# A change to a kernel

A Trainium2 kernel in Tile for eight cores. Each change is traced through the code before it is run; then its result is given, and at the end why.

## The inputs

From the reference program:

~~~python
kernel_name = 'mk_xattn_ffn_d1_seqx_r8_02c0a2'
~~~

The reference program's inputs, by name, type and shape, before any split over the cores:

~~~text
x: bfloat16 [4, 256, 128]
ctx_512: bfloat16 [4, 64, 64]
L0_xattn_Wk: bfloat16 [128, 128]
L0_xattn_bk: bfloat16 [128]
L0_xattn_Wq: bfloat16 [128, 128]
L0_xattn_bq: bfloat16 [128]
L0_xattn_Wv: bfloat16 [128, 128]
L0_xattn_bv: bfloat16 [128]
L0_xattn_Wck: bfloat16 [64, 128]
L0_xattn_bck: bfloat16 [128]
L0_xattn_Wcq: bfloat16 [128, 128]
L0_xattn_bcq: bfloat16 [128]
L0_xattn_Wcv: bfloat16 [64, 128]
L0_xattn_bcv: bfloat16 [128]
L0_xattn_Wp: bfloat16 [128, 128]
L0_xattn_bp: bfloat16 [128]
L0_ffn_Wr: bfloat16 [128, 32]
L0_ffn_br: bfloat16 [32]
L0_ffn_Wg_s: bfloat16 [128, 64]
L0_ffn_bg_s: bfloat16 [64]
L0_ffn_Wu_s: bfloat16 [128, 64]
L0_ffn_bu_s: bfloat16 [64]
L0_ffn_Wd_s: bfloat16 [64, 128]
L0_ffn_bd_s: bfloat16 [128]
L0_ffn_Wg: bfloat16 [32, 128, 64]
L0_ffn_bg: bfloat16 [32, 64]
L0_ffn_Wu: bfloat16 [32, 128, 64]
L0_ffn_bu: bfloat16 [32, 64]
L0_ffn_Wd: bfloat16 [32, 64, 128]
L0_ffn_bd: bfloat16 [32, 128]
~~~

## The kernel

This version passes the check below.

~~~python
import ml_dtypes
import numpy as np
from concourse import bass, mybir
from concourse.libnrt import PhysicalAddress, get_dma_mask_from_physical
from concourse.replica_groups import logical_to_physical_core_id
ACT = mybir.ActivationFunctionType
ALU = mybir.AluOpType
AX = mybir.AxisListType
BF = mybir.dt.bfloat16
F32 = mybir.dt.float32
NE = 8
EPS = 1e-5
P_ = "L0_xattn_"
F_ = "L0_ffn_"
def input_shard_spec():
    batch = ("core_a", "core_b")
    return {"x": (batch, None, None), "ctx_512": (batch, None, None)}
def parity_table():
    t = np.zeros((8, 128, 384), np.float32)
    for r in range(8):
        a = r % 2
        t[r, :, 0:128] = np.eye(128) * (1 - a)
        t[r, :, 128:256] = np.eye(128) * a
        row, q = np.arange(128)[:, None], np.arange(64)[None, :]
        pp, other = 32 * (row // 64) + row % 32, row // 32 % 2
        m = pp <= q - other * (1 - a)
        t[r, :, 256:320] = m
        t[r, :, 320:384] = np.roll(m, 64, axis=0)
    return t.astype(ml_dtypes.bfloat16)
def static_table():
    t = np.zeros((128, 132), np.float32)
    t[:, 0:128] = np.eye(128)
    for hh in range(4):
        t[:, 128 + hh] = (np.arange(128) % 32) // 8 == hh
    return t.astype(ml_dtypes.bfloat16)
def kernel(tc, ins, outs):
    nc = tc.nc
    PE, V, A, G, SP = nc.tensor, nc.vector, nc.scalar, nc.gpsimd, nc.sync
    out = outs[0]
    ptab = nc.inline_tensor(parity_table(), name="ptab")
    stab = nc.inline_tensor(static_table(), name="stab")
    X, F = (lambda n: ins[P_ + n]), (lambda n: ins[F_ + n])
    with (
        tc.sbuf_pool(name="w", bufs=1) as wp,
        tc.psum_pool(name="ps", bufs=1) as ps,
        tc.manual_schedule(),
    ):
        def sb(shape, name, dt=BF):
            return wp.tile(shape, dt, name=name)
        def pt(bank, shape, name, dt=F32):
            return ps.tile(shape, dt, name=name, offset=2048 * bank)
        def load(eng, src, shape, name):
            t = sb(shape, name)
            eng.dma_start(out=t[:], in_=src)
            return t
        def mm(o, l, r, start=True, stop=True, **kw):
            return PE.matmul(o, lhsT=l, rhs=r, start=start, stop=stop, **kw)
        def acc(o, l, r, start=False):
            mm(o, l, r, start, True, skip_group_check=True)
        ones = sb([128, 128], "ones")
        V.memset(ones[:], 1.0)
        ctx = sb([128, 128], "ctx")
        V.memset(ctx[:], 0.0)
        rows = sb([128, 1312], "rows")
        V.memset(rows[:, 0:512], 0.0)
        V.memset(rows[:, 512:1312], 0.0)
        wc2 = sb([128, 2, 128], "wc2")
        V.memset(wc2[64:128], 0.0)
        wgu = sb([128, 2, 128], "wgu")
        V.memset(wgu[:, :, 64:128], 0.0)
        wds = sb([128, 128], "wds")
        V.memset(wds[64:128], 0.0)
        x_sb = load(SP, ins["x"][0].rearrange("(p a) c -> p a c", a=2), [128, 2, 128], "x_sb")
        A.preload_act_table_set("abs_reciprocal_sqrt_and_small")
        pid = A.partition_id()
        ct = load(A, ptab[bass.ds(pid, 1), :, :].rearrange("o p f -> p (o f)"), [128, 384], "ct")
        wcq = load(A, X("Wcq")[:, :], [128, 128], "wcq")
        SP.dma_start(out=ctx[0:64, 0:64], in_=ins["ctx_512"][0])
        st = load(SP, stab[:, :], [128, 132], "st")
        wq = load(SP, X("Wq")[:, :], [128, 128], "wq")
        wk = load(SP, X("Wk")[:, :], [128, 128], "wk")
        SP.dma_start(out=wc2[0:64, 0, :], in_=X("Wck")[:, :])
        wv = load(SP, X("Wv")[:, :], [128, 128], "wv")
        SP.dma_start(out=wc2[0:64, 1, :], in_=X("Wcv")[:, :])
        R = {}
        off = 0
        for n, k in [(P_ + "bq", 128), (P_ + "bk", 128), (P_ + "bcq", 128), (P_ + "bck", 128),
                     (P_ + "bv", 128), (P_ + "bcv", 128), (P_ + "bp", 128),
                     (F_ + "bg_s", 128), (F_ + "bu_s", 128), (F_ + "bd_s", 128), (F_ + "br", 32)]:
            R[n] = rows[:, off : off + k]
            off += k
        def load_row(n):
            k = ins[n].shape[0]
            G.dma_start(out=R[n][0:1, 0:k], in_=ins[n].rearrange("(o n) -> o n", o=1))
        for n in ("bq", "bk", "bcq", "bck", "bv", "bcv", "bp"):
            load_row(P_ + n)
        for n in ("br", "bg_s", "bu_s", "bd_s"):
            load_row(F_ + n)
        bd4 = sb([128, 128], "bd4")
        G.dma_start(out=bd4[:], in_=F("bd")[:, :].unsqueeze(1).to_broadcast([32, 4, 128]))
        wg = sb([128, 32, 64], "wg")
        wu = sb([128, 32, 64], "wu")
        def load_half(t, n, e):
            SP.dma_start(out=t[:, e : e + 16, :], in_=F(n)[e : e + 16].rearrange("e c i -> c e i"))
        load_half(wg, "Wg", 0)
        bgu = sb([128, 8, 16], "bgu")
        V.memset(bgu[:, 2:8], 0.0)
        for z, n in enumerate(("bg", "bu")):
            SP.dma_start(out=bgu[:, z, :], in_=F(n).rearrange("e i -> (e i)").rearrange("(p k) -> p k", k=16))
        load_half(wg, "Wg", 16)
        wpj = load(SP, X("Wp")[:, :], [128, 128], "wpj")
        wr = load(SP, F("Wr")[:, :], [128, 32], "wr")
        load_half(wu, "Wu", 0)
        SP.dma_start(out=wgu[:, 0, 0:64], in_=F("Wg_s")[:, :])
        SP.dma_start(out=wgu[:, 1, 0:64], in_=F("Wu_s")[:, :])
        SP.dma_start(out=wds[0:64, :], in_=F("Wd_s")[:, :])
        load_half(wu, "Wu", 16)
        wd = load(SP, F("Wd").rearrange("e i c -> (e i) c").rearrange("(p k) c -> p k c", k=16), [128, 16, 128], "wd")
        every = sb([128, 8, 128], "every")
        G.memset(every[:], 0.0)
        G.tensor_scalar(bd4[:], bd4[:], 0.25, None, op0=ALU.mult)
        ident = st[:, 0:128]
        hm = st[:, 128:132]
        S0, S1 = ct[:, 0:128], ct[:, 128:256]
        mask = ct[:, 256:384].rearrange("p (s q) -> p s q", s=2)
        epst = sb([128, 1], "epst", F32)
        V.memset(epst[:], EPS)
        P = sb([128, 16, 4, 64], "P")
        Pc = sb([128, 16, 64], "Pc")
        va = sb([128, 2, 16, 9], "va")
        vca = sb([128, 8, 2, 9], "vca")
        V.memset(va[:, :, :, 8:9], 1.0)
        V.memset(vca[:], 0.0)
        V.memset(vca[0:64, :, 0, 8:9], 1.0)
        V.memset(vca[64:128, :, 1, 8:9], 1.0)
        V.memset(P[:, 0:8, 2, :], 0.0)
        st6 = sb([128, 2, 6], "st6", F32)
        mv = sb([128, 2, 2], "mv", F32)
        for a in range(2):
            V.bn_stats(st6[:, a, :], x_sb[:, a, :])
        for a in range(2):
            V.bn_aggr(mv[:, a, :], st6[:, a, :])
        rstd = sb([128, 2], "rstd", F32)
        A.activation(rstd[:], mv[:, :, 1], ACT.Abs_reciprocal_sqrt, bias=epst[:])
        A.preload_act_table_set("exp_and_others")
        xc = sb([128, 2, 128], "xc")
        for a in range(2):
            V.tensor_scalar(xc[:, a, :], x_sb[:, a, :], mv[:, a, 0:1], None, op0=ALU.subtract)
        sume = sb([128, 1], "sume", F32)
        V.memset(sume[:], 2e-9 / 32)
        xn = sb([128, 2, 128], "xn")
        for a in range(2):
            V.tensor_scalar(xn[:, a, :], xc[:, a, :], rstd[:, a : a + 1], None, op0=ALU.mult)
        def warm(t, n, k, fresh=False):
            for i in range(n):
                acc(t[:, 512 - k : 512], ones[:], ones[:, 0:1].to_broadcast([128, k]), fresh and i == 0)
        w0 = pt(3, [128, 512], "w0")
        warm(w0, 6, 512, True)
        ctp = pt(5, [128, 128], "ctp", BF)
        PE.transpose(ctp[:], ctx[:], ident)
        ctxT = sb([128, 2, 64], "ctxT")
        A.copy(ctxT[:], ctp[:, 0:64].unsqueeze(1).to_broadcast([128, 2, 64]))
        hmf = sb([128, 1], "hmf", F32)
        V.tensor_copy(hmf[:], hm[:, 3:4])
        qp = pt(0, [128, 128], "qp")
        qp2 = pt(2, [128, 128], "qp2")
        kp = [pt(1, [128, 2, 2, 32], "kp0"), pt(4, [128, 2, 2, 32], "kp1")]
        mm(qp[:], R[P_ + "bq"], ones[:], True, False)
        mm(qp2[:], R[P_ + "bq"], ones[:], True, False)
        xop = pt(6, [128, 128], "xop")
        xhp = pt(7, [128, 128], "xhp")
        mm(xop[:], xn[:, 0, :], S0, True, False)
        mm(xop[:], xn[:, 1, :], S1, False, True)
        mm(xhp[:], xn[:, 0, :], S1, True, False)
        mm(xhp[:], xn[:, 1, :], S0, False, True)
        for j in range(2):
            acc(kp[j][:].rearrange("p a b c -> p (a b c)"), R[P_ + "bk"], ones[:], True)
        xo = sb([128, 128], "xo")
        xh = sb([128, 128], "xh")
        V.tensor_copy(xo[:], xop[:])
        A.copy(xh[:], xhp[:])
        mm(qp[:], wq[:], xo[:], False, True)
        mm(qp2[:], wq[:], xo[:], False, True)
        qcp = pt(6, [128, 128], "qcp")
        for j in range(2):
            for z, x in enumerate((xo, xh)):
                if j == 0:
                    acc(kp[0][:, :, z, :], wk[:], x[:, 0:64])
                else:
                    for hf in range(2):
                        acc(kp[1][:, 1 - hf, z, :], wk[:], x[:, 64 + 32 * hf : 96 + 32 * hf])
        mm(qcp[:], R[P_ + "bcq"], ones[:], True, False)
        mm(qcp[:], wcq[:], xo[:], False, True)
        kcp = pt(7, [128, 64], "kcp")
        mm(kcp[:], R[P_ + "bck"], ones[:, 0:64], True, False)
        mm(kcp[:], wc2[:, 0, :], ctxT[:, 0, :], False, True)
        qbd = sb([128, 4, 128], "qbd")
        V.tensor_tensor(qbd[:, 0:3], qp[:].unsqueeze(1).to_broadcast([128, 3, 128]),
                        hm[:, 0:3].unsqueeze(2).to_broadcast([128, 3, 128]), op=ALU.mult)
        A.activation(qbd[:, 3, :], qp2[:], ACT.Copy, scale=hmf[:])
        kT = sb([128, 256], "kT")
        A.copy(kT[:, 0:128], kp[0][:].rearrange("p a b c -> p (a b c)"))
        V.tensor_copy(kT[:, 128:256], kp[1][:].rearrange("p a b c -> p (a b c)"))
        qcT = sb([128, 128], "qcT")
        A.copy(qcT[:], qcp[:])
        kcbd = sb([128, 4, 64], "kcbd")
        V.tensor_tensor(kcbd[:], kcp[:].unsqueeze(1).to_broadcast([128, 4, 64]),
                        hm.unsqueeze(2).to_broadcast([128, 4, 64]), op=ALU.mult)
        xall = sb([128, 2, 2, 2, 32], "xall")
        for z, x in enumerate((xo, xh)):
            V.tensor_copy(xall[:, 0, :, z, :], x[:, 0:64].rearrange("p (f q) -> p f q", f=2))
            for hf in range(2):
                V.tensor_copy(xall[:, 1, 1 - hf, z, :], x[:, 64 + 32 * hf : 96 + 32 * hf])
        bT = sb([128, 128], "bT")
        V.memset(P[:, 8:16, 2, :], 0.0)
        scale = float(np.float32(1.0 / np.sqrt(8)))
        def rows_of(g):
            return slice(32 * g, 32 * g + 32)
        def banks(tiles, g):
            return tiles[g // 2][:, 512 * (g % 2) : 512 * (g % 2) + 512].rearrange("p (h s q) -> p h s q", h=4, s=2)
        def scores_b(half):
            for g in (2 * half, 2 * half + 1):
                mm(banks(sB, g)[:, :, 0, :], kT[rows_of(g), 0:128], qbd[rows_of(g), :, 64:128])
            for j in range(2):
                for g in (2 * half, 2 * half + 1):
                    mm(banks(sB, g)[:, 2 * j : 2 * j + 2, 1, :],
                       kcbd[rows_of(g), 2 * j : 2 * j + 2, :].rearrange("p a b -> p (a b)"), qcT[rows_of(g), :])
        sA = pt(2, [128, 2, 8, 128], "sA")
        def block_a(g, low, j):
            return sA[:, g // 2, 7 * (g % 2) if low else 2 + 2 * (g % 2) + j, :].rearrange("p (h q) -> p h q", h=4)
        for j in range(2):
            for g in range(4):
                r = rows_of(g)
                mm(block_a(g, False, j), kT[r, 128 * j : 128 * j + 128], qbd[r, :, 64 * j + 32 : 64 * j + 64])
        for j in range(2):
            for g in range(4):
                r = rows_of(g)
                mm(block_a(g, True, j)[64 * j : 64 * j + 64], kT[r, 192 * j : 192 * j + 64], qbd[r, :, 64 * j : 64 * j + 32])
        sB = [pt(0, [128, 1024], "sB0"), pt(2, [128, 1024], "sB1")]
        scores_b(0)
        vp = pt(6, [128, 512], "vp")
        for j in range(2):
            v = vp[:, 128 * j : 128 * j + 128]
            acc(v, ones[:], R[P_ + "bv"], j == 0)
            acc(v, xall[:, j].rearrange("p a b c -> p (a b c)"), wv[:])
        warm(vp, 4, 256)
        vcp = pt(7, [128, 128], "vcp")
        mm(vcp[:], ones[:], R[P_ + "bcv"], True, False)
        mm(vcp[:], ctxT[:].rearrange("p a b -> p (a b)"), wc2[:, 1, :], False, True)
        E = sb([128, 3, 16, 32], "E")
        for half in range(2):
            A.activation(E[:, 0:2, 8 * half : 8 * half + 8, :].rearrange("p s (g h) q -> p g s (h q)", g=2),
                         sA[:, half, 2:6, :].rearrange("p (g s) x -> p g s x", g=2), ACT.Exp, scale=scale)
        A.activation(E[:, 2, :, :].rearrange("p (r g h) q -> p r g (h q)", r=2, g=2), sA[:, :, 0:8:7, :], ACT.Exp, scale=scale)
        def mask_high(half):
            hs = slice(8 * half, 8 * half + 8)
            V.tensor_tensor(P[:, hs, 0:4:3, 32:64], E[:, 0:2, hs, :].rearrange("p s h q -> p h s q"),
                            mask[:, :, 32:64].unsqueeze(1).to_broadcast([128, 8, 2, 32]), op=ALU.mult)
        def mask_low(half):
            hs = slice(8 * half, 8 * half + 8)
            V.tensor_tensor(P[:, hs, 0:4:3, 0:32], E[:, 2, hs, :].unsqueeze(2).to_broadcast([128, 8, 2, 32]),
                            mask[:, :, 0:32].unsqueeze(1).to_broadcast([128, 8, 2, 32]), op=ALU.mult)
        mask_high(0)
        mask_high(1)
        mask_low(0)
        V.tensor_copy(va[:, :, :, 0:8], vp[:, 0:256].rearrange("p (j h d) -> p j h d", j=2, h=16))
        for half in range(2):
            pr = slice(64 * half, 64 * half + 64)
            V.tensor_copy(vca[pr, :, half, 0:8], vcp[pr, :].rearrange("p (j two d) -> p j two d", j=8, two=2)[:, :, half, :])
        mask_low(1)
        scores_b(1)
        def exp_b(half, s):
            sv = sB[half][:].rearrange("p (h s q) -> p h s q", h=8, s=2)
            hs = slice(8 * half, 8 * half + 8)
            A.activation(Pc[:, hs, :] if s else P[:, hs, 1, :], sv[:, :, s, :], ACT.Exp, scale=scale)
        for s, half in ((0, 0), (0, 1), (1, 0), (1, 1)):
            exp_b(half, s)
        fin = sb([128, 128], "fin")
        def sums_in_range(rec):
            t1 = sb([128, 32], "t1")
            t2 = sb([128, 32], "t2")
            cnt = sb([128, 1], "cnt", F32)
            junk = sb([128, 32], "junk", F32)
            r = rec[:].rearrange("p a b -> p (a b)")
            V.tensor_scalar(t1[:], r, 1e-30, None, op0=ALU.is_ge)
            V.scalar_tensor_tensor(t2[:], r, 1e25, t1[:], op0=ALU.is_le, op1=ALU.mult)
            cp = pt(6, [128, 32], "cp")
            mm(cp[:], ones[:], t2[:])
            A.activation(junk[:], cp[:], ACT.Copy, accum_out=cnt[:])
            return cnt
        def attend_and_finish(checked):
            ysf = pt(6, [128, 16, 9], "ysf")
            ycr = pt(5, [128, 16, 9], "ycr")
            x1p = pt(7, [128, 512], "x1p")
            def pv_second(half):
                for h in range(8 * half, 8 * half + 8):
                    acc(ysf[:, h, :], P[:, h, 2:4, :].rearrange("p a b -> p (a b)"), va[:, 1, h, :], h == 0)
            def pv_first(half):
                for h in range(8 * half, 8 * half + 8):
                    acc(ysf[:, h, :], P[:, h, 0:2, :].rearrange("p a b -> p (a b)"), va[:, 0, h, :])
            def pv_cross(half):
                for pr in range(4 * half, 4 * half + 4):
                    acc(ycr[:, 2 * pr : 2 * pr + 2, :].rearrange("p a b -> p (a b)"),
                        Pc[:, 2 * pr : 2 * pr + 2, :].rearrange("p a b -> p (a b)"),
                        vca[:, pr, :, :].rearrange("p a b -> p (a b)"), pr == 0)
            pv_second(0)
            warm(x1p, 1, 256, True)
            pv_first(0)
            acc(x1p[:, 0:128], S0, x_sb[:, 0, :])
            acc(x1p[:, 0:128], S1, x_sb[:, 1, :])
            acc(x1p[:, 0:128], ones[:], R[P_ + "bp"])
            if checked:
                btp = pt(4, [128, 128], "btp")
                mm(btp[:], bgu[:].rearrange("p a b -> p (a b)"), ident)
                V.tensor_copy(bT[:], btp[:])
            warm(x1p, 1, 256)
            pv_second(1)
            pv_first(1)
            warm(x1p, 1, 256)
            pv_cross(0)
            warm(x1p, 1, 256)
            pv_cross(1)
            rec = sb([128, 2, 16], "rec", F32)
            yn = sb([128, 2, 16, 8], "yn")
            for z, y in enumerate((ysf, ycr)):
                V.reciprocal(rec[:, z, :], y[:, :, 8])
                V.tensor_tensor(yn[:, z], y[:, :, 0:8], rec[:, z, :].unsqueeze(2).to_broadcast([128, 16, 8]), op=ALU.mult)
            cnt = unsafe = None
            gp, up = {}, {}
            def bias_one(c, z):
                t = pt(((4, 2, 0, 4), (5, 3, 1, 5))[z][c], [128, 512], "gu"[z] + str(c))
                (gp, up)[z][c] = t
                k = 16 * z + 4 * c
                acc(t[:], bT[:], ident[:, k : k + 4].unsqueeze(2).to_broadcast([128, 4, 128]), True)
            def bias(c):
                bias_one(c, 0)
                bias_one(c, 1)
            bias_one(2, 0)
            ytp = [pt(6, [128, 128], "ytp0", BF), pt(3, [128, 128], "ytp1", BF)]
            PE.transpose(ytp[0][:], yn[:, 0].rearrange("p a b -> p (a b)"), ident)
            yT = sb([128, 2, 128], "yT")
            A.copy(yT[:, 0, :], ytp[0][:])
            A.preload_act_table_set("abs_reciprocal_sqrt_and_small")
            bias_one(2, 1)
            PE.transpose(ytp[1][:], yn[:, 1].rearrange("p a b -> p (a b)"), ident)
            if checked:
                cnt = sums_in_range(rec)
            acc(x1p[:, 0:128], yT[:, 0, :], wpj[:])
            warm(x1p, 1, 256)
            V.tensor_copy(yT[:, 1, :], ytp[1][:])
            acc(x1p[:, 0:128], yT[:, 1, :], wpj[:])
            bias(0)
            bias(1)
            s6 = sb([128, 6], "s6", F32)
            mv2 = sb([128, 2], "mv2", F32)
            V.bn_stats(s6[:], x1p[:, 0:128])
            V.bn_aggr(mv2[:], s6[:])
            rs2 = sb([128, 1], "rs2", F32)
            A.activation(rs2[:], mv2[:, 1:2], ACT.Abs_reciprocal_sqrt, bias=epst[:])
            A.preload_act_table_set("silu_and_others")
            xn2 = sb([128, 128], "xn2")
            V.tensor_scalar(xn2[:], x1p[:, 0:128], mv2[:, 0:1], rs2[:], op0=ALU.subtract, op1=ALU.mult)
            w2 = pt(6, [128, 512], "w2")
            warm(w2, 3, 256, True)
            xt2 = pt(6, [128, 128], "xt2", BF)
            PE.transpose(xt2[:], xn2[:], ident)
            warm(x1p, 1, 256)
            xT = sb([128, 128], "xT")
            V.tensor_copy(xT[:], xt2[:])
            wgf = wg[:].rearrange("p e i -> p (e i)").rearrange("p (q k) -> p k q", k=16)
            wuf = wu[:].rearrange("p e i -> p (e i)").rearrange("p (q k) -> p k q", k=16)
            sil = sb([128, 16, 128], "sil")
            su = sb([128, 16, 128], "su")
            act = sb([128, 16, 128], "act")
            def fl(z, c):
                return z[:, 4 * c : 4 * c + 4, :].rearrange("p a b -> p (a b)")
            def gate(c):
                for kk in range(4):
                    acc(gp[c][:, 128 * kk : 128 * kk + 128], wgf[:, 4 * c + kk, :], xT[:])
            def upp(c):
                for kk in range(4):
                    acc(up[c][:, 128 * kk : 128 * kk + 128], wuf[:, 4 * c + kk, :], xT[:])
            def silu(c):
                A.activation(fl(sil, c), gp[c][:], ACT.Silu)
            def su_mul(c):
                V.tensor_tensor(fl(su, c), fl(sil, c), up[c][:], op=ALU.mult)
            lg = x1p[:, 128:160]
            acc(lg, ones[:], R[F_ + "br"])
            acc(lg, xT[:], wr[:])
            lg2 = pt(6, [128, 32], "lg2")
            acc(lg2[:], ones[:], R[F_ + "br"], True)
            acc(lg2[:], xT[:], wr[:])
            top = sb([128, 8], "top", F32)
            V.max(top[:], lg)
            rest = sb([128, 32], "rest", F32)
            V.match_replace(rest[:], top[:], lg, -3.0e38)
            sel = sb([128, 32], "sel", F32)
            V.tensor_scalar(sel[:], rest[:], -1.0e38, None, op0=ALU.is_le)
            th = sb([128, 32], "th", F32)
            A.activation(th[:], lg2[:], ACT.Tanh, scale=0.5)
            wun = sb([128, 32, 4], "wun")
            ssum = sb([128, 1], "ssum", F32)
            V.scalar_tensor_tensor(wun[:], th[:].unsqueeze(2).to_broadcast([128, 32, 4]), 1.0,
                                   sel[:].unsqueeze(2).to_broadcast([128, 32, 4]), op0=ALU.add, op1=ALU.mult)
            def w_mul(c, eng=V):
                eng.tensor_tensor(act[:, 4 * c : 4 * c + 4, :], su[:, 4 * c : 4 * c + 4, :],
                                wbc[:].unsqueeze(1).to_broadcast([128, 4, 128]), op=ALU.mult)
            P2 = G if checked else V
            gate(0)
            silu(0)
            gate(1)
            silu(1)
            upp(0)
            gate(2)
            silu(2)
            upp(1)
            wtp = pt(6, [128, 128], "wtp", BF)
            PE.transpose(wtp[:], wun[:].rearrange("p a b -> p (a b)"), ident)
            bias_one(3, 0)
            gate(3)
            silu(3)
            upp(2)
            su_mul(0)
            wbc = sb([128, 128], "wbc")
            V.tensor_copy(wbc[:], wtp[:])
            w_mul(0, P2)
            su_mul(1)
            w_mul(1, P2)
            bias_one(3, 1)
            upp(3)
            su_mul(2)
            shp = pt(6, [128, 256], "shp")
            acc(shp[:, 0:128], R[F_ + "bg_s"], ones[:], True)
            acc(shp[:, 128:256], R[F_ + "bu_s"], ones[:])
            acc(shp[:, 0:128], wgu[:, 0, :], xT[:])
            acc(shp[:, 128:256], wgu[:, 1, :], xT[:])
            ssil = sb([128, 128], "ssil")
            A.activation(ssil[:], shp[:, 0:128], ACT.Silu)
            sjunk = sb([128, 32], "sjunk", F32)
            A.activation(sjunk[:], wun[:, :, 0], ACT.Identity, bias=sume[:], accum_out=ssum[:])
            su_mul(3)
            w_mul(2)
            if checked:
                unsafe = nc.values_load(
                    cnt[0:1, :].bitcast(mybir.dt.int32),
                    engines=[mybir.EngineType.PE, mybir.EngineType.Activation, mybir.EngineType.DVE],
                    skip_runtime_bounds_check_because="only compared, never an address")
            sact = sb([128, 128], "sact")
            V.tensor_tensor(sact[:], ssil[:], shp[:, 128:256], op=ALU.mult)
            w_mul(3)
            rinv = sb([128, 1], "rinv", F32)
            V.reciprocal(rinv[:], ssum[:])
            rp = pt(2, [128, 128], "rp")
            acc(rp[:], wbc[:], bd4[:], True)
            def down(c):
                for k in range(4 * c, 4 * c + 4):
                    acc(rp[:], act[:, k, :], wd[:, k, :])
            acc(x1p[:, 0:128], ones[:], R[F_ + "bd_s"])
            down(0)
            down(2)
            acc(x1p[:, 0:128], sact[:], wds[:])
            base = sb([128, 128], "base", F32)
            A.copy(base[:], x1p[:, 0:128])
            down(1)
            down(3)
            V.scalar_tensor_tensor(fin[:], rp[:], rinv[:], base[:], op0=ALU.mult, op1=ALU.add)
            return unsafe
        unsafe = attend_and_finish(True)
        with tc.If(unsafe != 0x45800000):
            mtp = pt(0, [128, 128], "mtp")
            mm(mtp[:], ct[:, 256:384], ident)
            madd = sb([128, 2, 128], "madd", F32)
            BIG = 1e38
            V.memset(madd[0:64, 1, :], -BIG)
            V.memset(madd[64:128, 0, :], 0.0)
            V.tensor_scalar(madd[0:64, 0, :], mtp[0:64], -1.0, BIG, op0=ALU.add, op1=ALU.mult)
            V.tensor_scalar(madd[64:128, 1, :], mtp[64:128], -1.0, BIG, op0=ALU.add, op1=ALU.mult)
            sm = sb([128, 4, 320], "sm", F32)
            mx = sb([128, 2, 4], "mx", F32)
            pb = sb([128, 4, 256], "pb")
            pcb = sb([128, 4, 64], "pcb")
            A.preload_act_table_set("exp_and_others")
            for g in range(4):
                r = rows_of(g)
                sp = pt(0, [128, 4, 256], "sp")
                sc = pt(2, [128, 4, 64], "sc")
                for hh in range(4):
                    mm(sp[:, hh, :], qbd[r, hh, :], kT[r, :])
                mm(sc[:].rearrange("p a b -> p (a b)"), qcT[r, :], kcbd[r].rearrange("p a b -> p (a b)"))
                V.tensor_tensor(sm[:, :, 0:256], sp[:],
                                madd[:].rearrange("p a b -> p (a b)").unsqueeze(1).to_broadcast([128, 4, 256]), op=ALU.add)
                V.reduce_max(mx[:, 0, :], sm[:, :, 0:256], axis=AX.X)
                V.reduce_max(mx[:, 1, :], sc[:], axis=AX.X)
                V.tensor_tensor(sm[:, :, 0:256], sm[:, :, 0:256],
                                mx[:, 0, :].unsqueeze(2).to_broadcast([128, 4, 256]), op=ALU.subtract)
                V.tensor_tensor(sm[:, :, 256:320], sc[:], mx[:, 1, :].unsqueeze(2).to_broadcast([128, 4, 64]), op=ALU.subtract)
                A.activation(pb[:], sm[:, :, 0:256], ACT.Exp, scale=scale)
                A.activation(pcb[:], sm[:, :, 256:320], ACT.Exp, scale=scale)
                tp = pt(3, [128, 4, 2, 128], "tp", BF)
                tcr = pt(4, [128, 4, 64], "tcr", BF)
                for hh in range(4):
                    for j in range(2):
                        PE.transpose(tp[:, hh, j, :], pb[:, hh, 128 * j : 128 * j + 128], ident)
                for j in range(2):
                    PE.transpose(tcr[:, 2 * j : 2 * j + 2, :].rearrange("p a b -> p (a b)"),
                                 pcb[:, 2 * j : 2 * j + 2, :].rearrange("p a b -> p (a b)"), ident)
                hs = slice(4 * g, 4 * g + 4)
                V.tensor_copy(P[:, hs, 0:2, :].rearrange("p h a b -> p h (a b)"), tp[:, :, 0, :])
                V.tensor_copy(P[:, hs, 3, :], tp[:, :, 1, 64:128])
                V.tensor_copy(Pc[:, hs, :], tcr[:])
            attend_and_finish(False)
        with tc.collective(replica_groups=[list(range(8))], shared_outs=[every[:]], sems=1) as cc:
            (recv,) = cc.sems
            for arm in tc.SwitchCoreId([mybir.EngineType.Pool]):
                me = arm.logical % 8
                root = logical_to_physical_core_id(arm.logical - me, arm.node_id_4)
                pa = PhysicalAddress.from_phys(root, node_id=arm.node_id_4)
                full = get_dma_mask_from_physical(arm.pa.phys, root)
                bits = [b for b in range(16) if full >> b & 1]
                cc.remote_dma(every[:, me, :], fin[:], remote_sem=recv, pid=pa.pnc, routing_id=pa.rid,
                              dma_engine_mask=sum(1 << b for b in bits[:NE]))
                if me == 0:
                    cc.wait_inc(recv, 8 * NE, acquire=[every[:]])
        SP.dma_start(out=out.rearrange("b (p a) c -> p b (a c)", a=2),
                     in_=every[:].rearrange("p (b a) c -> p b (a c)", a=2))
~~~

## The check

Each version is built for the chip and then run in the instruction-level simulator with its race detector on. The run must end, and the outputs must be finite and agree with the reference within bounds. A version can fail by a data race, a semaphore race, a deadlock, NaN or inf, wrong values, a read of memory that it has not written, or a refusal by the build. The simulator fills memory that was never written with NaN and refuses most reads of bytes that still belong to an earlier tile. Tile gives a tile its slot at its first write; tiles of one tag take their slots in the order in which the code first writes them, while other ready work may be reordered; a deadlock over slots is found when the kernel is built.

## Change 1, to the kernel above

~~~diff
--- before.py
+++ after.py
@@ -47,8 +47,8 @@
     ):
         def sb(shape, name, dt=BF):
             return wp.tile(shape, dt, name=name)
-        def pt(bank, shape, name, dt=F32):
-            return ps.tile(shape, dt, name=name, offset=2048 * bank)
+        def pt(bank, shape, name, dt=F32, at=0):
+            return ps.tile(shape, dt, name=name, offset=2048 * bank + at)
         def load(eng, src, shape, name):
             t = sb(shape, name)
             eng.dma_start(out=t[:], in_=src)
@@ -151,6 +151,7 @@
         xn = sb([128, 2, 128], "xn")
         for a in range(2):
             V.tensor_scalar(xn[:, a, :], xc[:, a, :], rstd[:, a : a + 1], None, op0=ALU.mult)
+        V.memset(P[:, 8:16, 2, :], 0.0)
         def warm(t, n, k, fresh=False):
             for i in range(n):
                 acc(t[:, 512 - k : 512], ones[:], ones[:, 0:1].to_broadcast([128, k]), fresh and i == 0)
@@ -164,11 +165,11 @@
         V.tensor_copy(hmf[:], hm[:, 3:4])
         qp = pt(0, [128, 128], "qp")
         qp2 = pt(2, [128, 128], "qp2")
-        kp = [pt(1, [128, 2, 2, 32], "kp0"), pt(4, [128, 2, 2, 32], "kp1")]
+        kp = [pt(1, [128, 2, 2, 32], "kp0"), pt(7, [128, 2, 2, 32], "kp1")]
         mm(qp[:], R[P_ + "bq"], ones[:], True, False)
         mm(qp2[:], R[P_ + "bq"], ones[:], True, False)
-        xop = pt(6, [128, 128], "xop")
-        xhp = pt(7, [128, 128], "xhp")
+        xop = pt(3, [128, 128], "xop")
+        xhp = pt(4, [128, 128], "xhp")
         mm(xop[:], xn[:, 0, :], S0, True, False)
         mm(xop[:], xn[:, 1, :], S1, False, True)
         mm(xhp[:], xn[:, 0, :], S1, True, False)
@@ -191,9 +192,9 @@
                         acc(kp[1][:, 1 - hf, z, :], wk[:], x[:, 64 + 32 * hf : 96 + 32 * hf])
         mm(qcp[:], R[P_ + "bcq"], ones[:], True, False)
         mm(qcp[:], wcq[:], xo[:], False, True)
-        kcp = pt(7, [128, 64], "kcp")
-        mm(kcp[:], R[P_ + "bck"], ones[:, 0:64], True, False)
-        mm(kcp[:], wc2[:, 0, :], ctxT[:, 0, :], False, True)
+        kcp = pt(7, [128, 64], "kcp", at=512)
+        acc(kcp[:], R[P_ + "bck"], ones[:, 0:64])
+        acc(kcp[:], wc2[:, 0, :], ctxT[:, 0, :])
         qbd = sb([128, 4, 128], "qbd")
         V.tensor_tensor(qbd[:, 0:3], qp[:].unsqueeze(1).to_broadcast([128, 3, 128]),
                         hm[:, 0:3].unsqueeze(2).to_broadcast([128, 3, 128]), op=ALU.mult)
@@ -212,7 +213,6 @@
             for hf in range(2):
                 V.tensor_copy(xall[:, 1, 1 - hf, z, :], x[:, 64 + 32 * hf : 96 + 32 * hf])
         bT = sb([128, 128], "bT")
-        V.memset(P[:, 8:16, 2, :], 0.0)
         scale = float(np.float32(1.0 / np.sqrt(8)))
         def rows_of(g):
             return slice(32 * g, 32 * g + 32)
@@ -225,17 +225,17 @@
                 for g in (2 * half, 2 * half + 1):
                     mm(banks(sB, g)[:, 2 * j : 2 * j + 2, 1, :],
                        kcbd[rows_of(g), 2 * j : 2 * j + 2, :].rearrange("p a b -> p (a b)"), qcT[rows_of(g), :])
-        sA = pt(2, [128, 2, 8, 128], "sA")
-        def block_a(g, low, j):
-            return sA[:, g // 2, 7 * (g % 2) if low else 2 + 2 * (g % 2) + j, :].rearrange("p (h q) -> p h q", h=4)
+        sA = [pt(2, [128, 2, 4, 128], "sA0"), pt(4, [128, 2, 4, 128], "sA1")]
+        def block_a(g, k):
+            return sA[g // 2][:, g % 2, k, :].rearrange("p (h q) -> p h q", h=4)
         for j in range(2):
             for g in range(4):
                 r = rows_of(g)
-                mm(block_a(g, False, j), kT[r, 128 * j : 128 * j + 128], qbd[r, :, 64 * j + 32 : 64 * j + 64])
+                mm(block_a(g, 2)[64 * j : 64 * j + 64], kT[r, 192 * j : 192 * j + 64], qbd[r, :, 64 * j : 64 * j + 32])
         for j in range(2):
             for g in range(4):
                 r = rows_of(g)
-                mm(block_a(g, True, j)[64 * j : 64 * j + 64], kT[r, 192 * j : 192 * j + 64], qbd[r, :, 64 * j : 64 * j + 32])
+                mm(block_a(g, j), kT[r, 128 * j : 128 * j + 128], qbd[r, :, 64 * j + 32 : 64 * j + 64])
         sB = [pt(0, [128, 1024], "sB0"), pt(2, [128, 1024], "sB1")]
         scores_b(0)
         vp = pt(6, [128, 512], "vp")
@@ -249,9 +249,8 @@
         mm(vcp[:], ctxT[:].rearrange("p a b -> p (a b)"), wc2[:, 1, :], False, True)
         E = sb([128, 3, 16, 32], "E")
         for half in range(2):
-            A.activation(E[:, 0:2, 8 * half : 8 * half + 8, :].rearrange("p s (g h) q -> p g s (h q)", g=2),
-                         sA[:, half, 2:6, :].rearrange("p (g s) x -> p g s x", g=2), ACT.Exp, scale=scale)
-        A.activation(E[:, 2, :, :].rearrange("p (r g h) q -> p r g (h q)", r=2, g=2), sA[:, :, 0:8:7, :], ACT.Exp, scale=scale)
+            A.activation(E[:, :, 8 * half : 8 * half + 8, :].rearrange("p s (g h) q -> p g s (h q)", g=2),
+                         sA[half][:, :, 0:3, :], ACT.Exp, scale=scale)
         def mask_high(half):
             hs = slice(8 * half, 8 * half + 8)
             V.tensor_tensor(P[:, hs, 0:4:3, 32:64], E[:, 0:2, hs, :].rearrange("p s h q -> p h s q"),
@@ -261,12 +260,12 @@
             V.tensor_tensor(P[:, hs, 0:4:3, 0:32], E[:, 2, hs, :].unsqueeze(2).to_broadcast([128, 8, 2, 32]),
                             mask[:, :, 0:32].unsqueeze(1).to_broadcast([128, 8, 2, 32]), op=ALU.mult)
         mask_high(0)
-        mask_high(1)
         mask_low(0)
         V.tensor_copy(va[:, :, :, 0:8], vp[:, 0:256].rearrange("p (j h d) -> p j h d", j=2, h=16))
         for half in range(2):
             pr = slice(64 * half, 64 * half + 64)
             V.tensor_copy(vca[pr, :, half, 0:8], vcp[pr, :].rearrange("p (j two d) -> p j two d", j=8, two=2)[:, :, half, :])
+        mask_high(1)
         mask_low(1)
         scores_b(1)
         def exp_b(half, s):
@@ -361,7 +360,7 @@
             xn2 = sb([128, 128], "xn2")
             V.tensor_scalar(xn2[:], x1p[:, 0:128], mv2[:, 0:1], rs2[:], op0=ALU.subtract, op1=ALU.mult)
             w2 = pt(6, [128, 512], "w2")
-            warm(w2, 3, 256, True)
+            warm(w2, 1, 256, True)
             xt2 = pt(6, [128, 128], "xt2", BF)
             PE.transpose(xt2[:], xn2[:], ident)
             warm(x1p, 1, 256)
~~~

### Trace

1. The hunks in order:
   - `pt` gains `at=0`, added to `2048 * bank`.
   - The memset of `P[:, 8:16, 2, :]` moves ahead of `warm`; its old line goes.
   - `kp1` moves from bank 4 to 7, `xop` from 6 to 3, `xhp` from 7 to 4.
   - `kcp` sits in bank 7 at byte 512, and its two `mm` calls become `acc` calls without start.
   - `sA` becomes two tiles of [128, 2, 4, 128], banks 2-3 and 4-5. `block_a(g, k)` indexes them, and the low loop runs before the high loop.
   - Three exps become two, each over `[:, :, 0:3, :]`.
   - `mask_high(1)` moves behind the `vca` copies.
   - `warm(w2, 3, ...)` becomes one matmul.

2. Memset move. `P` has its first write in `V.memset(P[:, 0:8, 2, :], 0.0)`, which is still earlier. The later writers touch slots 0 and 3 (`0:4:3`) and slot 1 (`exp_b`). Slot 2 of heads 8-15 has no other writer before `pv_second(1)`, so it is zero there.

3. Bank 3. `w0` holds all 2048 bytes of bank 3 and gets six start/accumulate matmuls that nobody reads. `xop` then writes bytes 0-511 with start=True, on the same engine and in program order; the skill page on PSUM says matmul writes land in issue order. `w2` followed by `xt2` in bank 6 is the same kind of handover. `xop` is read by `V.tensor_copy(xo[:], xop[:])`, after both of its matmuls. Neighbours at that time are `qp2` in bank 2, `xhp` in bank 4 and `ctp` in bank 5, so each has its own bank.

4. Banks 4 and 6. `xhp` is the first tile in bank 4 now that `kp1` has left, and `A.copy(xh[:], xhp[:])` is its only reader. Bank 6 starts with `qcp`, whose first matmul has start=True. Stale bits matter in neither.

5. Do the bits under `kcp` start clear? The `kp1` bias matmul `acc(kp[j]..., R[P_ + "bk"], ones[:], True)` writes columns 0-127 of bank 7 with M=128, four quadrants. The Trainium skill's PSUM page states that a first matmul clears the bits of the entire 2 KiB bank over the quadrants written. `kcp` takes bytes 512-767, columns 128-191. Between the clear and `kcp`, bank 7 sees only `kp1` matmuls on columns 0-127, without start. So `acc(kcp[:], R[P_ + "bck"], ...)` overwrites and sets bits, and `acc(kcp[:], wc2[:, 0, :], ...)` adds. The value is bias plus product. The kernel already leans on the bank-wide clear at `acc(shp[:, 128:256], R[F_ + "bu_s"], ones[:])`.

6. Does `kcp` damage `kp1`? Its writes carry no start and use other columns. `kp1` has all its accumulations issued before `kcp`: with j = 1, z = 0,1 and hf = 0,1, four matmuls. Both sums stay intact.

7. Can VectorE read `kp1` while TensorE writes `kcp` in bank 7? Code order is: `kp1` matmuls, two `qcp` matmuls, two `kcp` matmuls, then `V.tensor_copy(kT[:, 128:256], kp[1]...)`. Data alone makes the copy wait only for `kp1`, and nothing else on VectorE waits for `kcp` first; `qbd` needs only `qp`. If dependences followed tile bytes alone, this would be a bank conflict. Tile keeps bank-level dependencies and serializes two engines on one bank within a tensor; if that rule reached here, the copy, traced after the `kcp` writes, would wait for them. Whether that reaches two tiles placed by hand in one bank is not shown. The other possible trouble is padding of a PSUM tile to a bank: 14336 + 512 + 2048 = 16896 exceeds 16384, while the real end is 14336 + 512 + 256 = 15104. The printed lines do not show whether a hand-given offset is padded. This access stays the main doubt.

8. What follows in bank 7? `vcp` takes bytes 0-511 with start=True, while `kcp` lies beyond it. `kcbd` is the only reader of `kcp`, and `scores_b(0)` reads `kcbd` on TensorE before `vcp` is issued, so that wait orders the read of `kcp` before `vcp`. The `kp1` read is ordered by the score matmuls that use `kT`. `x1p` comes later still and covers the entire bank.

9. `sA` placement. One g takes 4*128*4 = 2048 bytes, so g = 0,1,2,3 sit in banks 2,3,4,5. Row tiles (rows 32g) therefore never share a bank, which matters because the skill's PSUM page says different row tiles on one bank collide. Earlier holders are `qp2` (read for `qbd`), `xop`, `xhp` and `ctp`; all their reads precede through `qbd`, `kT` and `ctxT`. `sB1` in banks 2-3 has its first write in `scores_b(1)`, after the exps in code.

10. `block_a` by hand. Low, g=0, j=0: `sA0[0:64, 0, 2]` from `kT[0:32, 0:64]` and `qbd[..., 0:32]`, 4*32 = 128 columns. Low, j=1: partitions 64-127 from `kT[:, 192:256]`. Together they fill k=2. High, g=3, j=1: `sA1[:, 1, 1]` from `kT[96:128, 128:256]` and queries 96-127. k=3 stays unwritten, and the exp reads only `0:3`. Clears during the high loop touch bits alone, and no block accumulates.

11. Exp shapes. The output `E[:, :, 8h:8h+8, :]` becomes [128, 2, 3, 128] with steps 128, 512 and 1; the input is [128, 2, 3, 128]. Head 8*half + 4*gi + h matches g = 2*half + gi, and s = 0,1,2 match k. The old low read used the same head order. ScalarE reading over two banks is no wider than before.

12. Masks. `mask_high(0)` and `mask_low(0)` read heads 0-7, produced by the first exp. `mask_high(1)` and `mask_low(1)` read heads 8-15. `pv_second` and `pv_first` come after all four. The `va` and `vca` copies read only `vp` and `vcp`.

13. `warm(w2, 1, 256, True)` drops two matmuls that nobody reads; `xt2` then takes the bank.

14. Weighing. Arithmetic, bits, row tiles and mappings all come out. The riskiest access is the copy of `kp1` beside the `kcp` matmuls in bank 7, closed by bank-level dependencies only if they reach two tiles placed by hand in one bank, with the copy traced after `acc(kcp[:], wc2[:, 0, :], ctxT[:, 0, :])`. A conflict there, or a refusal of the sub-bank offset, is the remaining risk. The forecast is a pass, with moderate confidence.

Verdict before the run: it passes the check (chance of passing: 62 in 100).

### Result

The version was refused by the build.

~~~text
AssertionError: offset=14848 for "kcp" in pool "ps" must be at least 0 and a multiple of 2048, the PSUM bank size
~~~

## Trying a fix

Step 14 named a refusal of the sub-bank offset: 2048 * 7 + 512 = 14848 for "kcp" in pool "ps", remainder 512 against 2048. Only `at=512` in the change sets it. `kcp` must keep bytes 512-767, so it becomes columns 128-191 of the bank-aligned `kp1` tile; `at` goes out.

~~~diff
--- before.py
+++ after.py
@@ -48,6 +48,6 @@
         def sb(shape, name, dt=BF):
             return wp.tile(shape, dt, name=name)
-        def pt(bank, shape, name, dt=F32, at=0):
-            return ps.tile(shape, dt, name=name, offset=2048 * bank + at)
+        def pt(bank, shape, name, dt=F32):
+            return ps.tile(shape, dt, name=name, offset=2048 * bank)
         def load(eng, src, shape, name):
             t = sb(shape, name)
@@ -166,5 +166,5 @@
         qp = pt(0, [128, 128], "qp")
         qp2 = pt(2, [128, 128], "qp2")
-        kp = [pt(1, [128, 2, 2, 32], "kp0"), pt(7, [128, 2, 2, 32], "kp1")]
+        kp = [pt(1, [128, 2, 2, 32], "kp0"), pt(7, [128, 3, 2, 32], "kp1")]
         mm(qp[:], R[P_ + "bq"], ones[:], True, False)
         mm(qp2[:], R[P_ + "bq"], ones[:], True, False)
@@ -176,5 +176,5 @@
         mm(xhp[:], xn[:, 1, :], S0, False, True)
         for j in range(2):
-            acc(kp[j][:].rearrange("p a b c -> p (a b c)"), R[P_ + "bk"], ones[:], True)
+            acc(kp[j][:, 0:2].rearrange("p a b c -> p (a b c)"), R[P_ + "bk"], ones[:], True)
         xo = sb([128, 128], "xo")
         xh = sb([128, 128], "xh")
@@ -193,7 +193,7 @@
         mm(qcp[:], R[P_ + "bcq"], ones[:], True, False)
         mm(qcp[:], wcq[:], xo[:], False, True)
-        kcp = pt(7, [128, 64], "kcp", at=512)
-        acc(kcp[:], R[P_ + "bck"], ones[:, 0:64])
-        acc(kcp[:], wc2[:, 0, :], ctxT[:, 0, :])
+        kcp = kp[1][:, 2].rearrange("p a b -> p (a b)")
+        acc(kcp, R[P_ + "bck"], ones[:, 0:64])
+        acc(kcp, wc2[:, 0, :], ctxT[:, 0, :])
         qbd = sb([128, 4, 128], "qbd")
         V.tensor_tensor(qbd[:, 0:3], qp[:].unsqueeze(1).to_broadcast([128, 3, 128]),
@@ -202,9 +202,9 @@
         kT = sb([128, 256], "kT")
         A.copy(kT[:, 0:128], kp[0][:].rearrange("p a b c -> p (a b c)"))
-        V.tensor_copy(kT[:, 128:256], kp[1][:].rearrange("p a b c -> p (a b c)"))
+        V.tensor_copy(kT[:, 128:256], kp[1][:, 0:2].rearrange("p a b c -> p (a b c)"))
         qcT = sb([128, 128], "qcT")
         A.copy(qcT[:], qcp[:])
         kcbd = sb([128, 4, 64], "kcbd")
-        V.tensor_tensor(kcbd[:], kcp[:].unsqueeze(1).to_broadcast([128, 4, 64]),
+        V.tensor_tensor(kcbd[:], kcp.unsqueeze(1).to_broadcast([128, 4, 64]),
                         hm.unsqueeze(2).to_broadcast([128, 4, 64]), op=ALU.mult)
         xall = sb([128, 2, 2, 2, 32], "xall")
~~~

Every remaining offset is `2048 * bank`. `kp1` spans 3 * 2 * 32 = 192 columns, 768 bytes of bank 7; its bias matmul still clears the bits beneath `kcp`. Sharing one tile also puts the `kT` copy under bank ordering against the `kcp` matmuls. Risks are the sliced views and a second fault hidden behind the build refusal, perhaps in the new `sA` tiles. Neither shows in a recount, so a pass is likely. Chance of passing: 87 in 100.

The patched version passed the check.

The run confirms that the build takes the placement and that the outputs agree; the patched version was not run on a chip. The patch cures the fault for the check and keeps bank 7. "`kcp` must keep bytes 512-767" is too strong: bank 5 looks free once `ctxT` is copied, a placement that no run tested.

## Why change 1 failed

The deciding rule comes from the message: an explicit offset in pool "ps" has to be a whole number of PSUM banks. Size is not the trouble that the message names. The assertion concerns placement, before any matmul, wait or accumulate bit matters. Before the change `pt` could form only `2048 * bank`, so no call could break the rule.

On a chip. The build refuses this version, so no program exists and nothing reaches a chip.

The trace in hindsight. Step 7 is where the trace went wrong. It computed 14336 + 512 and noticed that padding would give 16896, and wrote that "The printed lines do not show whether a hand-given offset is padded". It never asked whether the offset is allowed at all, and it wrongly made the order of the `kp1` copy "the main doubt". Step 14 repeated that error by calling the copy "the riskiest access"; it named "a refusal of the sub-bank offset" as a remaining risk but still forecast a pass. Legality of the placement should have been settled before steps 5, 6 and 8 argued about bits and order for a tile that could not be placed.

Evidence was available. In the kernel before the change every `pt` offset is `2048 * bank`, and accumulation groups that share a bank while both are in use are slices of one tile: `shp[:, 0:128]` and `shp[:, 128:256]`, or `lg = x1p[:, 128:160]` beside `x1p[:, 0:128]`.

The bit argument of step 5 holds, and the patched version rests on it in the same bank. With `kp1` and `kcp` in one tile, the doubt of step 7 about bank-level order across two tiles falls away.

To carry over. When a change gives a hand-placed PSUM tile an offset that is not a whole number of 2048-byte banks, expect the build to refuse it, as it did here, before tracing bits and order. Two results can share a bank as slices of one tile, as `kp1` and `kcp` do in the patched version.
